# A change to a kernel

A Trainium2 kernel in Tile. Each change is traced through the code before it is run; then its result is given, and at the end why.

## The inputs

From the reference program:

~~~python
kernel_name = 'mk_macaron_d1_jaxref_r4_9d5a06'
~~~

The reference program's inputs, by name, type and shape:

~~~text
L0_attn_x: float32 [4, 1024, 256]
L0_attn_lnq_s: float32 [256]
L0_attn_lnq_b: float32 [256]
L0_attn_Wq: float32 [256, 1024]
L0_attn_bq: float32 [1024]
L0_attn_lnk_s: float32 [256]
L0_attn_lnk_b: float32 [256]
L0_attn_Wk: float32 [256, 1024]
L0_attn_bk: float32 [1024]
L0_attn_lnv_s: float32 [256]
L0_attn_lnv_b: float32 [256]
L0_attn_Wv: float32 [256, 1024]
L0_attn_bv: float32 [1024]
L0_attn_Wo: float32 [1024, 256]
L0_attn_bo: float32 [256]
L0_attn_lnm_s: float32 [256]
L0_attn_lnm_b: float32 [256]
L0_attn_W1: float32 [256, 512]
L0_attn_b1: float32 [512]
L0_attn_W2: float32 [512, 256]
L0_attn_b2: float32 [256]
L0_ffn_gate_W: float32 [256, 8]
L0_ffn_W1: float32 [8, 256, 128]
L0_ffn_b1: float32 [8, 128]
L0_ffn_W2: float32 [8, 128, 256]
L0_ffn_b2: float32 [8, 256]
L0_ffn_Ws1: float32 [256, 128]
L0_ffn_bs1: float32 [128]
L0_ffn_Ws2: float32 [128, 256]
L0_ffn_bs2: float32 [256]
L0_ffn_route_scale: float32 []
~~~

## The kernel

This version passes the check below. Parts that the changes do not touch are left out, as marked.

~~~python
import math
import concourse.bass as bass
import concourse.tile as tile
from concourse import mybir, bass_isa
from concourse.masks import make_identity
F32 = mybir.dt.float32
F16 = mybir.dt.float16
I32 = mybir.dt.int32
AF = mybir.ActivationFunctionType
ALU = mybir.AluOpType
AX = mybir.AxisListType
PSUM = bass.MemoryType.PSUM
P = 128
D = 256
S = 1024
NT = S // P
H = 16
HD = 64
NPAIR = H // 2
E = 8
HID = 128
MH = 512
EPS = 1e-5
CX = 4.0
CXA = 0.125
CQK = 2.0
AQK = CXA * CQK
CV = 256.0
AV = CXA * CV
CWO = 32.0
CW1 = 32.0
CG = 16.0
CW2 = 32.0
NOSYNC = mybir.DependencyInfo(mybir.DependencyClass.NoSync, mybir.DependencyReason.DATA)
ORDER = (8, 0, 1, 2, 3, 4, 5, 6, 7)
GP = ()
LP = ()
BC = 0
KEEP = 1
SPL = 1
OD = 4
TQ = 0
BXF = 1
BWQ = 1
QG = 'sync'
QO = 'sync'
JL = 0.3
BX = 2
AHEAD = 1
KW = 8
FILL = 0.75
JOBS = (0.35, 0.35, 0.35, 0.1)
BLD = 2
BU = 4
BGB = 2
BH = 1
BAT = 2
PR = (0, 200, 50)
XP = 1
AP_ = 1
SY = 3
OY = 0
MY = 0
GELU_C = 0.044715
PN = 1
RB = 1
BWO = 1
PLO = 8
HACT = (0, 0, 1)
NPT = 4
BPT = 3
BPK = 4
LT = 1
LV = 4
class Job:
    def __init__(self, prep, burst, second, after=None, dep=None):
        self.prep, self.burst, self.second = prep, burst, second
        self.after, self.dep, self.done = after, dep, False
class Kernel:
    def __init__(self, tc, a, nb):
        self.tc, self.nc, self.a, self.nb = tc, tc.nc, a, nb
        self.n = 0
        self.fill, self.owed = [], 0.0
        self.jobs, self.job_owed, self.runner, self.idle = [], 0.0, self.run_jobs(), True
        self.behind = None
        self.before, self.since, self.in_gelu = {}, {}, False
        self.held, self.kept = {}, []
        self.paced = []
    def tile(self, pool, shape, dt, tag, **kw):
        self.n += 1
        return pool.tile(shape, dt, tag=tag, name=f"{tag}_{self.n}", **kw)
    def S_(self):
        return self.tile(self.psS, [P, 1024], F32, "S")[:]
    def F_(self):
        return self.tile(self.psF, [P, 512], F32, "F")
    def run(self):
        tc = self.tc
        with tc.tile_pool(name="const", bufs=1) as self.cp, \
             tc.tile_pool(name="main", bufs=1) as self.mp, \
             tc.tile_pool(name="dram", bufs=1, space=bass.MemoryType.DRAM) as self.dp, \
             tc.tile_pool(name="psS", bufs=2, space=PSUM) as self.psS, \
             tc.tile_pool(name="psA", bufs=1, space=PSUM) as self.psA, \
             tc.tile_pool(name="psF", bufs=2, space=PSUM) as self.psF:
            self.x1d = [self.tile(self.dp, [S, D], F32, f"x1d{b}") for b in range(self.nb)]
            self.gd = self.tile(self.dp, [2 * self.nb, E, S], F32, "gd")
            self.av = self.tile(self.psA, [P, 4, P], F32, "av", bufs=2)
            self.xa, self.h, self.ln1, self.unbiased = {}, {}, {}, []
            with tc.tile_pool(name="setup", bufs=3) as self.sp:
# ... lines 109 to 121 left out
            with tc.tile_pool(name="att", bufs=1) as self.ap:
# ... lines 123 to 125 left out
                self.finish_jobs(self.last)
    def push(self, rank, g):
        at = len(self.fill)
        while at and self.fill[at - 1][0] > rank:
            at -= 1
        self.fill.insert(at, (rank, g))
        return g
    def pump(self, budget, job_budget):
        self.owed += budget
        while self.owed > 0 and self.fill:
            self.step()
        self.owed = min(self.owed, 1.0)
        self.job_owed += job_budget
        while self.job_owed > 0 and not (self.idle and not self.jobs):
            self.job_step()
        self.job_owed = min(self.job_owed, 1.0)
    def step(self):
        item = self.fill[0]
        c = next(item[1], None)
        if c is None:
            self.fill.remove(item)
        else:
            self.owed -= c
    def job_step(self):
        self.job_owed -= next(self.runner)
    def run_jobs(self):
        last = None
        def prep_next():
            if self.jobs and (self.jobs[0].dep is None or self.jobs[0].dep.done):
                next(self.jobs[0].prep, None)
        def end():
            nonlocal last
            if last is not None:
                for c in last.after() if last.after else ():
                    yield c
                last.done = True
                last = None
        while True:
# ... lines 164 to 172 left out
            hp = self.tile(self.mp, [P, 2, E + 1, 512], F16, "hp", bufs=BH)
# ... lines 174 to 182 left out
    def late(self, i, name):
        if name is not None:
            self.tc.add_manual_dep(i.ins, name, NOSYNC, reason="order")
    def tabled(self, out, in_, func, **kw):
        i = self.nc.scalar.activation(out, in_, func, **kw).ins
        gelu = func == AF.Gelu
        if gelu != self.in_gelu:
            self.before, self.since, self.in_gelu = self.since, {}, gelu
        for name in [self.since["last"]] if func != AF.Tanh and "last" in self.since else self.before.values():
            self.tc.add_manual_dep(i, name, NOSYNC, reason="table order")
        self.since[i.name if func == AF.Tanh else "last"] = i.name
    def drain(self, g=None):
        while self.fill and (g is None or any(x[1] is g for x in self.fill)):
            self.step()
    def finish_jobs(self, jobs):
        while not all(j.done for j in jobs):
            self.job_step()
    def finish(self, g):
        for _ in g:
            pass
    def split_w(self, src, scale, col, name, width):
        nc = self.nc
        C = src.shape[1]
        if name is None:
            hi = self.tile(self.sp, [P, C, width], F16, "sph", bufs=2)
            lo = self.tile(self.sp, [P, C, width], F16, "spl", bufs=2)
        else:
            hi = self.cp.tile([P, C, width], F16, tag=name + "h", name=name + "h")
            lo = self.cp.tile([P, C, width], F16, tag=name + "l", name=name + "l")
# ... lines 212 to 226 left out
        return hi, lo, go()
    def split_to(self, src, scale, col, dram, at):
        C, width = src.shape[1:]
        hi, lo, g = self.split_w(src, scale, col, None, width)
        yield from g
        for i, t in enumerate((hi, lo)):
            self.nc.sync.dma_start(dram[i, :, at:at + C * width].rearrange("p (c n) -> p c n", c=C), t[:])
    def split_now(self, *args):
        hi, lo, g = self.split_w(*args)
        for _ in g:
            pass
        return hi, lo
    def cols(self, ap, n, name):
        t = self.cp.tile([P, n], F32, tag=name, name=name)
        self.nc.sync.dma_start(t[:], ap.rearrange("(c p) -> p c", p=P), allow_slow_non_contiguous=True)
        return t
    def load_w(self, ap, c, width):
        t = self.tile(self.sp, [P, c, width], F32, "wload")
        self.nc.sync.dma_start(t[:], ap.rearrange("(c p) n -> p c n", p=P))
        return t
    def bias_cols(self, w, bcol, scale, base, name):
        nc = self.nc
        n = base.shape[1]
        out = self.cp.tile([P, n], F32, tag=name, name=name)
        ps = self.av[:, 0, :]
# ... lines 252 to 257 left out
        nc.vector.tensor_tensor(out[:], ps[:, :n], base[:], ALU.add)
        nc.vector.tensor_scalar(out[:], out[:], scale, None, ALU.mult)
        return out
    def row_bcast(self, ap, n, name):
        t = self.cp.tile([P, n], F32, tag=name, name=name)
        self.nc.sync.dma_start(t[:], ap.rearrange("(o n) -> o n", o=1).broadcast_to([P, n]))
        return t
    def setup_ffn(self):
        nc, a, cp = self.nc, self.a, self.cp
        self.ident = cp.tile([P, P], F32, tag="ident", name="ident")
        make_identity(nc, self.ident[:])
        gw = self.tile(self.sp, [P, 2, E], F32, "gwl", bufs=1)
        nc.sync.dma_start(gw[:], a["gW"].rearrange("(c p) n -> p c n", p=P))
        self.rs = self.row_bcast(a["rs"], 1, "rs")
        wf = self.tile(self.sp, [P, E + 1, 512], F32, "wf", bufs=1)
        for kc in range(2):
            nc.sync.dma_start(wf[:, :E, kc * HID:(kc + 1) * HID],
                              a["W1f"][:, kc * P:(kc + 1) * P, :].rearrange("e p h -> p e h"))
            nc.sync.dma_start(wf[:, E, kc * HID:(kc + 1) * HID], a["Ws1"][kc * P:(kc + 1) * P, :])
        self.b1 = cp.tile([P, E + 1], F32, tag="b1f", name="b1f")
        nc.sync.dma_start(self.b1[:, :E], a["b1f"].rearrange("e p -> p e"), allow_slow_non_contiguous=True)
        nc.sync.dma_start(self.b1[:, E:], a["bs1"].rearrange("(p o) -> p o", o=1), allow_slow_non_contiguous=True)
        nc.sync.dma_start(wf[:, :E, 2 * HID:], a["W2f"].rearrange("e p n -> p e n"))
        nc.sync.dma_start(wf[:, E, 2 * HID:], a["Ws2"])
        b2 = self.tile(self.sp, [E + 1, 1, D], F32, "b2f", bufs=1)
        nc.sync.dma_start(b2[:E, 0, :], a["b2f"])
        nc.sync.dma_start(b2[E:E + 1, 0, :], a["bs2"].rearrange("(o n) -> o n", o=1))
        self.gw = self.split_now(gw, CW1, None, "gw", E)
        self.rank = cp.tile([P, NT, E], F32, tag="rank", name="rank")
        nc.gpsimd.iota(self.rank[:], [[0, NT], [-1, E]], base=E, channel_multiplier=0,
                       allow_small_or_imprecise_dtypes=True)
        self.gth = cp.tile([E + 1, S], F16, tag="gth", name="gth")
        self.gtl = cp.tile([E + 1, S], F16, tag="gtl", name="gtl")
        nc.gpsimd.memset(self.gth[:], CG)
        nc.gpsimd.memset(self.gtl[:], 0.0)
        yield 0
        self.wfs = cp.tile([P, E + 1, 2, 512], F16, tag="wfs", name="wfs")
        for e in range(E + 1):
            self.late(nc.scalar.mul(self.wfs[:, e, 0, :], wf[:, e, :], CW1), self.held["hi"])
            nc.vector.scalar_tensor_tensor(self.wfs[:, e, 1, :], wf[:, e, :], CW1, self.wfs[:, e, 0, :],
                                           ALU.mult, ALU.subtract)
        self.b2h = cp.tile([E + 1, D], F16, tag="b2h", name="b2h")
        self.b2l = cp.tile([E + 1, D], F16, tag="b2l", name="b2l")
        nc.scalar.mul(self.b2h[:], b2[:, 0, :], CW2)
        nc.vector.scalar_tensor_tensor(self.b2l[:], b2[:, 0, :], CW2, self.b2h[:], ALU.mult, ALU.subtract)
    def setup_attention(self):
        nc, a, cp = self.nc, self.a, self.cp
        self.mk = cp.tile([1, 2, P], F16, tag="mk", name="mk")
        nc.gpsimd.memset(self.mk[:], 0.0)
        nc.gpsimd.memset(self.mk[:, 0, P - 1:P], -999.0)
        nc.gpsimd.memset(self.mk[:, 1, 0:1], 1.0)
        self.V = []
        for i in range(2):
            t = cp.tile([P, NT, 2, 129], F16, tag=f"V{i}", name=f"V{i}")
            nc.gpsimd.memset(t[:, :, :, 64:65], 1.0)
            self.V.append(t)
        yield 0
        self.wqd = self.tile(self.dp, [NPAIR, P, 3, 2, 2, P], F16, "wqd")
        self.bqkv = []
        for i, n in enumerate("qkv"):
            s = self.cols(a[f"ln{n}_s"], 2, f"ln{n}s")
            bc = self.cols(a[f"ln{n}_b"], 2, f"ln{n}b")
            base = self.cols(a[f"b{n}"], NPAIR, f"b{n}base")
            w = self.load_w(a[f"W{n}"], 2, H * HD)
            bias = self.bias_cols(w, bc, AQK if i < 2 else AV, base, f"bias{n}")
            yield 0
            hi, lo, g = self.split_w(w, CQK if i < 2 else CV, s, None, H * HD)
            yield from g
            for l, t in enumerate((hi, lo)):
                for kc in range(2):
                    nc.sync.dma_start(self.wqd[:, :, i, l, kc].rearrange("c p n -> p c n"),
                                      t[:, kc].rearrange("p (c n) -> p c n", c=NPAIR))
            self.bqkv.append(bias)
        self.wod = self.tile(self.dp, [2, P, 8 * D], F16, "wod")
        w = self.load_w(a["Wo"], 8, D)
        self.bo = self.row_bcast(a["bo"], D, "bo")
        bv = self.tile(self.sp, [P, NPAIR, P], F32, "bvb", bufs=1)
        nc.vector.tensor_copy(bv[:], self.bqkv[2][:].unsqueeze(2).to_broadcast([P, NPAIR, P]))
        ps = self.av[:, 2:4, :].rearrange("p a b -> p (a b)")
        for c in range(NPAIR):
            nc.tensor.matmul(ps, bv[:, c, :], w[:, c, :], start=(c == 0), stop=(c == NPAIR - 1))
        nc.vector.scalar_tensor_tensor(self.bo[:], ps, 1.0 / AV, self.bo[:], ALU.mult, ALU.add)
        yield from self.split_to(w, CWO, None, self.wod, 0)
        s = self.cols(a["lnm_s"], 2, "lnms")
        bc = self.cols(a["lnm_b"], 2, "lnmb")
        base = self.cols(a["b1"], 4, "b1base")
        w = self.load_w(a["W1"], 2, MH)
        self.mb1 = self.bias_cols(w, bc, 1.0, base, "mb1")
        hi, lo, g = self.split_w(w, CW1, s, "mw1", MH)
        yield from g
        self.mw1 = hi, lo
        w = self.load_w(a["W2"], 4, D)
        hi, lo, g = self.split_w(w, CW2, None, "mw2", D)
        yield from g
        self.mw2 = hi, lo
        self.mb2 = self.row_bcast(a["b2"], D, "mb2")
    def stats(self, x, mv, r, twice=False):
        nc = self.nc
        for t in range(4):
            st = self.tile(self.mp, [P, 6], F32, "bst", bufs=2)
            nc.vector.bn_stats(st[:], x[:, t, :])
            nc.vector.bn_aggr(mv[:, t, :], st[:])
            if t % 2:
                yield 0
        k = 2 if twice else 1
        v = self.tile(self.mp, [P, 4, 2], F32, "var", bufs=2)[:, :, :k]
        nc.vector.tensor_scalar(v[:, :, 0], mv[:, :, 1], EPS, None, ALU.add)
        if twice:
            nc.vector.scalar_tensor_tensor(v[:, :, 1], v[:, :, 0], EPS, mv[:, :, 1], ALU.mult, ALU.add)
        o = r[:, :, :k]
        u = self.tile(self.mp, [P, 4, 2], F32, "rsq", bufs=2)[:, :, :k]
        nc.vector.tensor_scalar(o.bitcast(I32), v.bitcast(I32), 1, None, ALU.logical_shift_right)
        nc.vector.tensor_scalar(o.bitcast(I32), o.bitcast(I32), -1, 0x5f3759df, ALU.mult, ALU.add)
        for _ in range(3):
            nc.vector.tensor_tensor(u, o, o, ALU.mult)
            nc.vector.scalar_tensor_tensor(u, u, -0.5, v, ALU.mult, ALU.mult)
            nc.vector.scalar_tensor_tensor(o, u, 1.5, o, ALU.add, ALU.mult)
        nc.vector.tensor_scalar(o[:, :, k - 1], o[:, :, k - 1], CXA if twice else CX, None, ALU.mult)
        yield 0
    def ln_tiles(self, name, bufs=2):
        return (self.tile(self.mp, [P, 4, 2], F32, name + "mv", bufs=bufs),
                self.tile(self.mp, [P, 4, 2], F32, name + "r", bufs=bufs))
    def transposed(self, x, mv, r, xt, dma):
        nc = self.nc
        for g in range(0, 4, 2):
            xn = self.tile(self.mp, [P, 2, D], F32, "ld", bufs=BLD)
            for t in range(2):
                i = g + t
                nc.vector.tensor_scalar(xn[:, t, :], x[:, i, :], mv[:, i, 0:1], r[:, i:i + 1],
                                        ALU.subtract, ALU.mult)
            if dma:
                st = self.tile(self.mp, [P, 2, 2, D], F16, "xs", bufs=2)
# ... lines 390 to 404 left out
    def half_tile(self):
        return self.tile(self.mp, [P, 4, 4, P], F16, "xF", bufs=BXF)
    def mm(self, *args, start, **kw):
        i = self.nc.tensor.matmul(*args, start=start, **kw).ins
        if start and self.behind is not None:
            self.tc.add_manual_dep(i, self.behind, NOSYNC, reason="pace")
    def mm3(self, out, wh, wl, xh, xl, first=True, last=True):
        mm = self.mm
        mm(out, wh, xh, start=first, stop=False)
        mm(out, wh, xl, start=False, stop=False)
        mm(out, wl, xh, start=False, stop=last)
    def router(self, xt, slot, half, burst):
# ... lines 417 to 419 left out
        ps = self.S_() if burst else self.F_()
# ... lines 421 to 425 left out
        def new(tag):
            return self.tile(wk, [P, n, E], F32, tag)[:]
        def new1(tag):
            return self.tile(wk, [P, n], F32, tag)[:]
# ... lines 430 to 460 left out
        for i in range(2):
            nc.vector.tensor_tensor(tops[i], tops[i], den, ALU.mult)
            nc.vector.tensor_tensor(ones[i], ones[i], tops[i].unsqueeze(2).to_broadcast([P, n, E]), ALU.mult)
        nc.vector.tensor_tensor(g, ones[0], ones[1], ALU.add)
        yield 0
        gt = self.tile(wk, [E, 512], F32, "ld", bufs=BLD)
        ps = self.S_() if burst else self.F_()
        for t in range(4):
            last = nc.tensor.transpose(ps[:E, t * P:(t + 1) * P], g[:, t, :], self.ident[:])
        self.held.setdefault("gates", last.ins.name)
        o = slice(half * 512, half * 512 + 512)
        nc.scalar.copy(gt[:], ps[:E, :512])
        getattr(nc, QO).dma_start(self.gd[slot, :, o], gt[:])
        nc.scalar.copy(self.gth[:E, o], gt[:])
        last = nc.vector.tensor_tensor(self.gtl[:E, o], gt[:], self.gth[:E, o], ALU.subtract)
        self.held.setdefault("router", last.ins.name)
        yield 0
    def ffn(self, x, slot, half, burst, after, dep=None):
        nc, wk = self.nc, self.mp
        mm = self.mm
        xt = None
        def prep():
            nonlocal xt
            mv, r = self.ln_tiles("f")
            yield from self.stats(x(), mv, r)
            xt = self.half_tile()
            yield from self.transposed(x(), mv, r[:, :, 0], xt, not burst)
            yield from self.router(xt, slot, half, burst)
        def burst(hp):
            hs = slice(half * 512, half * 512 + 512)
            for i, e in enumerate(ORDER):
                ps = self.F_()
                for kc in range(2):
                    ks = slice(kc * HID, (kc + 1) * HID)
                    self.mm3(ps[:].rearrange("p (t c) -> p t c", t=4), self.wfs[:, e, 0, ks], self.wfs[:, e, 1, ks],
                             xt[:, :, kc, :], xt[:, :, 2 + kc, :], first=(kc == 0), last=(kc == 1))
                u = self.tile(wk, [P, 512], F32, "u", bufs=BU)
                self.tabled(u[:], ps[:], AF.Gelu, bias=self.b1[:, e:e + 1], scale=1.0 / (CX * CW1))
                if e == E:
                    nc.scalar.mul(hp[:, 0, e], u[:], CG)
                    nc.vector.scalar_tensor_tensor(hp[:, 1, e], u[:], CG, hp[:, 0, e], ALU.mult, ALU.subtract)
                    continue
                gb = self.tile(wk, [P, 512], F32, "gb", bufs=BGB)
                getattr(nc, QG).dma_start(gb[:], self.gd[slot, e, hs].unsqueeze(0).broadcast_to([P, 512]))
                (nc.gpsimd if e in GP else nc.vector).tensor_tensor(u[:], u[:], gb[:], ALU.mult)
                nc.scalar.copy(hp[:, 0, e], u[:])
                (nc.gpsimd if e in LP else nc.vector).tensor_tensor(hp[:, 1, e], u[:], hp[:, 0, e], ALU.subtract)
            yield BC
        def second(t, hp):
            acc = self.F_()[:, :D]
            ts = slice(t * P, (t + 1) * P)
            tg = slice(half * 512 + t * P, half * 512 + (t + 1) * P)
            for n, e in enumerate(ORDER):
                wh, wl = self.wfs[:, e, 0, 256:], self.wfs[:, e, 1, 256:]
                self.mm3(acc, hp[:, 0, e, ts], hp[:, 1, e, ts], wh, wl, first=(n == 0), last=False)
                if (n + 1) % SY == 0 and n < E:
                    yield .325 * SY
            self.mm3(acc, self.gth[:, tg], self.gtl[:, tg], self.b2h[:], self.b2l[:], first=False)
            xs = x()[:, t, :]
            nc.vector.scalar_tensor_tensor(xs, acc, 0.5 / (CG * CW2), xs, ALU.mult, ALU.add)
            yield .325 * ((E + 1) % SY or SY)
        return Job(prep(), burst, second, after, dep)
    def half_of(self, a, half):
        return a[half * 512:half * 512 + 512].rearrange("(t p) d -> p t d", p=P)
    def load_x(self, b, half):
        x = self.tile(self.mp, [P, 4, D], F32, "x", bufs=BX)
        getattr(self.nc, QO).dma_start(x[:], self.half_of(self.a["x"][b], half))
        return x
    def front(self, b, xs=None):
# ... lines 530 to 532 left out
        def job(half):
            def x():
                if half not in xs:
                    xs[half] = self.load_x(b, half)
                return xs[half]
            def after():
                getattr(nc, QO).dma_start(self.half_of(self.x1d[b], half), x()[:])
                ln = self.ln_tiles("a", 6)
                self.ln1[b].append(ln)
                yield from self.stats(x(), *ln, True)
                if b == 0:
                    yield from self.front_ln(b, half, x())
            return self.ffn(x, 2 * b, half, b == 0, after=after)
        return [job(0), job(1)]
    def front_ln(self, b, half, x=None):
        nc, mp = self.nc, self.mp
        if half == 0:
            self.h[b] = self.tile(mp, [P, NT, D], F32, "h", bufs=2)
            self.xa[b] = self.tile(mp, [P, NT, 4, P], F16, "xA")
        hs = slice(half * 4, half * 4 + 4)
        h, xa = self.h[b][:, hs], self.xa[b][:, hs]
        if x is None:
            x = h
            getattr(nc, QO).dma_start(h, self.half_of(self.x1d[b], half))
        mv, r = self.ln1[b][half]
        yield from self.transposed(x, mv, r[:, :, 1], xa, b > 0)
        for t in range(4):
            nc.vector.tensor_scalar(h[:, t, :], x[:, t, :], mv[:, t, 0:1], r[:, t, 0:1], ALU.subtract, ALU.mult)
        self.unbiased.append(h)
        if b:
            self.add_bo()
        yield 0
    def add_bo(self):
        for h in self.unbiased:
            self.nc.gpsimd.tensor_tensor(h, h, self.bo[:].unsqueeze(1).to_broadcast([P, 4, D]), ALU.add)
        self.unbiased = []
    def project_qk(self, b, p):
        nc = self.nc
        xa = self.xa[b]
        if (b, p) not in self.wq:
            self.load_wq(b, p)
        w = self.wq[b, p]
        st = self.tile(self.ap, [P, 2, 2, S], F16, "qk", bufs=2)
        self.staged[b, p] = st
        for i in range(2):
            wh, wl, bias = w[:, i, 0], w[:, i, 1], self.bqkv[i]
            hi, lo = st[:, i, 0], st[:, i, 1]
            for g in range(2):
                o = slice(g * 512, g * 512 + 512)
                ps = self.F_()
                for kc in range(2):
                    self.mm3(ps[:].rearrange("p (t c) -> p t c", t=4), wh[:, kc], wl[:, kc],
                             xa[:, g * 4:g * 4 + 4, kc, :], xa[:, g * 4:g * 4 + 4, 2 + kc, :],
                             first=(kc == 0), last=(kc == 1))
                nc.scalar.activation(hi[:, o], ps[:], AF.Identity, bias=bias[:, p:p + 1], scale=1.0)
                nc.vector.scalar_tensor_tensor(lo[:, o], ps[:], bias[:, p:p + 1], hi[:, o], ALU.add, ALU.subtract)
                yield 1.3
    def load_wq(self, b, p):
        w = self.tile(self.mp, [P, 3, 2, 2, P], F16, "wq", bufs=BWQ)
        self.nc.sync.dma_start(w[:], self.wqd[p])
        self.wq[b, p] = w
    def stack(self, b, p, j):
        dma = self.nc.sync.dma_start
        st = self.staged[b, p]
        own, other = slice(j * 64, j * 64 + 64), slice(64 - j * 64, 128 - j * 64)
        AC = self.tile(self.ap, [P, 2, S], F16, "AC", bufs=2)
        dma(AC[own], st[own, :, 0])
        dma(AC[other], st[own].rearrange("p i l s -> p (i l) s")[:, 1:3])
        self.stacks[b, p, j] = AC[:, 0], AC[:, 1], st[own, 0, 0], st[own, 1, 1]
    def project_v(self, b, p):
        nc = self.nc
        xa = self.xa[b]
        V = self.V[(b * NPAIR + p) % 2]
        w = self.wq.pop((b, p))
        wh, wl = w[:, 2, 0], w[:, 2, 1]
        for g in range(2):
            ps = self.F_()
            for t in range(4):
                for kc in range(2):
                    self.mm3(ps[:, t * P:(t + 1) * P], xa[:, g * 4 + t, kc, :], xa[:, g * 4 + t, 2 + kc, :], wh[:, kc], wl[:, kc],
                             first=(kc == 0), last=(kc == 1))
            src = ps[:].rearrange("p (t j d) -> p t j d", t=4, j=2)
            vs = V[:, g * 4:g * 4 + 4]
            nc.scalar.copy(vs[:, :, :, 0:64], src)
            nc.vector.tensor_tensor(vs[:, :, :, 65:129], src, vs[:, :, :, 0:64], ALU.subtract)
            yield 1.4
    def att_transposed(self, b, p, att):
        nc = self.nc
        st = self.tile(self.ap, [P, 2, S], F16, "pk", bufs=BPK)
        av = att[:].rearrange("p t d -> p (t d)")
        nc.scalar.copy(st[:, 0], av)
        (nc.gpsimd if AP_ else nc.vector).tensor_tensor(st[:, 1], av, st[:, 0], ALU.subtract)
        aT = self.tile(self.ap, [P, 2, S], F16, "aT", bufs=BAT)
        nc.sync.dma_start_transpose(aT[:].rearrange("p i (t c) -> p (i t) c", c=P), st[:].rearrange("p i k -> p (i k)"))
        self.aT[b, p] = aT[:, 0], aT[:, 1]
        yield 0.3
    def scores(self, i):
        nc, ap = self.nc, self.ap
        mm = nc.tensor.matmul
        b, p, j, t = self.chunks[i]
        A, C, qh, kl = self.stacks[b, p, j]
        qs = slice(t * P, (t + 1) * P)
        ps = self.S_()
        for h in range(2):
            hs = slice(h * 512, h * 512 + 512)
            mm(ps[:, hs], A[:, qs], C[:, hs], start=True, stop=False, skip_group_check=True)
            if t == 0 and h:
                mm(ps[:, S - P:], self.mk[:, 1, :], self.mk[:, 0, :], start=False, stop=False, skip_group_check=True)
            mi = mm(ps[:, hs], qh[:, qs], kl[:, hs], start=False, stop=True, skip_group_check=True)
        self.paced.append(mi.ins.name)
        mx = self.tile(ap, [P, 1], F32, "mx", bufs=4)
        nc.vector.tensor_reduce(mx[:], ps, AX.X, ALU.max, negate=True)
        pt = self.tile(ap, [P, S], F32, "pt", bufs=BPT)
        self.tabled(pt[:], ps, AF.Exp, bias=mx[:], scale=1.0)
        self.live[i] = pt
    def turned(self, i):
        nc = self.nc
        pt = self.live[i]
        pk = self.tile(self.ap, [P, 2, S], F16, "pk", bufs=BPK)
        if HACT[i % len(HACT)]:
            nc.scalar.copy(pk[:, 0], pt[:])
        else:
            nc.vector.tensor_copy(pk[:, 0], pt[:])
        s = PLO * P
        if PLO:
            nc.gpsimd.tensor_tensor(pk[:, 1, :s], pt[:, :s], pk[:, 0, :s], ALU.subtract)
        if PLO < NT:
            nc.vector.tensor_tensor(pk[:, 1, s:], pt[:, s:], pk[:, 0, s:], ALU.subtract)
        pT = self.tile(self.ap, [P, 2 * NT, P], F16, "pT", bufs=NPT)
        nc.sync.dma_start_transpose(pT[:], pk[:].rearrange("p i k -> p (i k)"))
        self.live[i] = pT
    def values(self, i):
        nc, ap = self.nc, self.ap
        mm = nc.tensor.matmul
        b, p, j, t = self.chunks[i]
        pT = self.live.pop(i)
        V = self.V[(b * NPAIR + p) % 2]
        first = t % 3 == 0
        if first:
            self.avt = self.tile(self.psA, [P, 3, 129], F32, "av", bufs=2)
            if t == 0:
                self.raw = self.tile(ap, [P, NT, 129], F32, "raw", bufs=RB)
        o = self.avt[:, t % 3, :]
        for k in range(NT):
            mm(o, pT[:, k, :], V[:, k, j, :], start=(k == 0 and first), stop=False, skip_group_check=True)
            mm(o[:, 0:65], pT[:, NT + k, :], V[:, k, j, 0:65], start=False, stop=(k == NT - 1), skip_group_check=True)
        if t == 0 and j == 0:
            self.att[b, p] = self.tile(ap, [P, NT, P], F32, "at")
        raw = self.raw
        if t % 3 == 2 or t == NT - 1:
            nc.scalar.copy(raw[:, t - t % 3:t + 1], self.avt[:, :t % 3 + 1])
        if t == NT - 1:
            rc = self.tile(ap, [P, NT], F32, "rc", bufs=2)
            nc.vector.reciprocal(rc[:], raw[:, :, 64])
            nc.gpsimd.tensor_tensor(raw[:, :, 0:64], raw[:, :, 0:64], raw[:, :, 65:129], ALU.add)
            nc.vector.tensor_tensor(self.att[b, p][:, :, j * 64:j * 64 + 64], raw[:, :, 0:64],
                                    rc[:].unsqueeze(2).to_broadcast([P, NT, 64]), ALU.mult)
    def attention(self):
        self.staged, self.stacks, self.aT, self.live, self.att, self.wq = {}, {}, {}, {}, {}, {}
        self.chunks = [(b, p, j, t) for b in range(self.nb) for p in range(NPAIR) for j in range(2)
                       for t in range(NT)]
        N = len(self.chunks)
        self.finish(self.project_qk(0, 0))
        self.finish(self.project_v(0, 0))
        self.stack(0, 0, 0)
        fronts, backs = dict(enumerate(self.fronts)), {}
        self.owed = self.job_owed = 0.0
        for k in range(2 if AHEAD else 1, min(3, self.nb)):
            self.jobs += fronts[k]
        later = []
        for i in range(N + LV):
            if i < N:
                b, p, j, t = self.chunks[i]
                nxt = (b, p + 1) if p + 1 < NPAIR else (b + 1, 0)
                more = nxt[0] < self.nb
                if j == 0 and t == 0:
                    if p + 1 == NPAIR and more:
                        self.finish_jobs(fronts[b + 1])
                        if b - 1 in backs:
                            self.finish_jobs(backs[b - 1])
                        self.push(1, self.front_ln(b + 1, 0))
                        self.push(1, self.front_ln(b + 1, 1))
                if j == 0 and t == 1:
                    self.stack(b, p, 1)
                if j == 0 and t == TQ and more:
                    qk = self.push(1, self.project_qk(*nxt))
                if j == 1 and t == 0 and more and BWQ > 1:
                    after = (nxt[0], nxt[1] + 1) if nxt[1] + 1 < NPAIR else (nxt[0] + 1, 0)
                    if after[0] < self.nb:
                        self.load_wq(*after)
                if j == 0 and t == 6 and more:
                    pv = self.push(3, self.project_v(*nxt))
                if j == 1 and t == 2 and more:
                    self.drain(qk)
                    self.stack(*nxt, 0)
                if j == 1 and t == NT - 1 and more:
                    self.drain(pv)
            if 0 <= i - LT < N:
                with self.tc.high_priority(offset=PR[0]):
                    self.turned(i - LT)
            if i < N:
                with self.tc.high_priority(offset=PR[1]):
                    self.scores(i)
            self.behind = self.paced[max(0, min(i, N - 1) - KW)]
            self.pump(FILL, JOBS[b % len(JOBS)] if more else JL)
            if 0 <= i - LV < N:
                b, p, j, t = self.chunks[i - LV]
                with self.tc.high_priority(offset=PR[2]):
                    self.values(i - LV)
                if t == NT - 1 and j == 1:
                    self.push(2, self.att_transposed(b, p, self.att.pop((b, p))))
                    if p % 2:
                        later.append((i + OD, b, p))
            if later and (i >= later[0][0] or i == N + LV - 1):
                _, b, p = later.pop(0)
                self.push(2, self.outproj(b, p - 1))
                if p == NPAIR - 1:
                    backs[b] = self.back(b)
                    self.push(2, self.queue(backs[b], b))
                    if b + 3 < self.nb:
                        fronts[b + 3] = self.front(b + 3)
                        self.push(2, self.queue(fronts[b + 3]))
    def outproj(self, b, p):
        nc, mp = self.nc, self.mp
        h = self.h[b]
        w = self.tile(mp, [P, 2, 2, D], F16, "wo", bufs=BWO)
# ... lines 759 to 772 left out
    def queue(self, jobs, b=None):
        if b == self.nb - 2:
            self.kept = jobs[-KEEP:]
            jobs = jobs[:-KEEP]
        elif b == self.nb - 1 and self.kept:
            jobs = jobs[:2] + self.kept + jobs[2:]
        self.jobs += jobs
        yield 0
    def back(self, b):
        nc, mp = self.nc, self.mp
        h = self.h[b]
        burst = b == self.nb - 1
        def half_h(half):
            return lambda: h[:, half * 4:half * 4 + 4]
        def after(half):
            getattr(nc, QO).dma_start(self.half_of(self.a["out"][b], half), half_h(half)())
            yield 0
        m = [self.mlp(b, half, half_h(half)(), burst) for half in range(2)]
        self.last = [self.ffn(half_h(half), 2 * b + 1, half, burst, lambda half=half: after(half), m[half])
                     for half in range(2)]
        return m + self.last
    def mlp(self, b, half, h, burst):
        nc, mp = self.nc, self.mp
# ... lines 796 to 798 left out
        def prep():
# ... lines 800 to 804 left out
            for g in range(0, 4, 2):
                y = self.tile(mp, [P, 2, D], F32, "ld", bufs=BLD)
# ... lines 807 to 811 left out
        def burst(hp):
            for c in range(4):
# ... lines 814 to 818 left out
                u = self.tile(mp, [P, 512], F32, "u", bufs=BU)
                v = self.tile(mp, [P, 512], F32, "u", bufs=BU)
# ... lines 821 to 828 left out
        def second(t, hp):
            acc = self.F_()[:, :D]
            ts = slice(t * P, (t + 1) * P)
            for c in range(4):
                self.mm3(acc, hp[:, 0, c, ts], hp[:, 1, c, ts], w2h[:, c, :], w2l[:, c, :],
                         first=(c == 0), last=(c == 3))
            hv = h[:, t, :]
            nc.vector.scalar_tensor_tensor(hv, acc, 1.0 / (CG * CW2), hv, ALU.mult, ALU.add)
            yield 1.3
        return Job(prep(), burst, second)
_MAP = {"x": "L0_attn_x", "gW": "L0_ffn_gate_W", "W1f": "L0_ffn_W1", "b1f": "L0_ffn_b1", "W2f": "L0_ffn_W2",
# ... lines 840 to 844 left out
def kernel(**inputs):
# ... lines 846 to 850 left out
    for short, name in _MAP.items():
# ... lines 852 to 855 left out
        aps[short] = nc.dram_tensor(f"in_{name}_dram", v.shape, mybir.dt.from_np(v.dtype), kind="ExternalInput").ap()
    shape = arrays["in_L0_attn_x_dram"].shape
    aps["out"] = nc.dram_tensor("out_0_dram", shape, F32, kind="ExternalOutput").ap()
# ... lines 859 to 863 left out
~~~

## The check

Each version is built for the chip and then run in the instruction-level simulator with its race detector on. The run must end, and the outputs must be finite and agree with the reference within bounds. A version can fail by a data race, a semaphore race, a deadlock, NaN or inf, wrong values, a read of memory that it has not written, or a refusal by the build. The simulator fills memory that was never written with NaN and refuses most reads of bytes that still belong to an earlier tile. Tile gives a tile its slot at its first write; tiles of one tag take their slots in the order in which the code first writes them, while other ready work may be reordered; a deadlock over slots is found when the kernel is built.

## Change 1, to the kernel above

~~~diff
--- before.py
+++ after.py
@@ -52,7 +52,7 @@
 JOBS = (0.35, 0.35, 0.35, 0.1)
 BLD = 2
 BU = 4
-BGB = 2
+BGB = 4
 BH = 1
 BAT = 2
 PR = (0, 200, 50)
@@ -65,13 +65,14 @@
 PN = 1
 RB = 1
 BWO = 1
-PLO = 8
-HACT = (0, 0, 1)
-NPT = 4
+HACT = (1,)
 BPT = 3
 BPK = 4
 LT = 1
-LV = 4
+LV = 3
+NV = 3
+LM = 6
+CM = 256.0
 class Job:
     def __init__(self, prep, burst, second, after=None, dep=None):
         self.prep, self.burst, self.second = prep, burst, second
@@ -269,6 +270,8 @@
         gw = self.tile(self.sp, [P, 2, E], F32, "gwl", bufs=1)
         nc.sync.dma_start(gw[:], a["gW"].rearrange("(c p) n -> p c n", p=P))
         self.rs = self.row_bcast(a["rs"], 1, "rs")
+        self.mhalf = cp.tile([P, 4, 2], F32, tag="mhalf", name="mhalf")
+        nc.gpsimd.memset(self.mhalf[:], -0.5)
         wf = self.tile(self.sp, [P, E + 1, 512], F32, "wf", bufs=1)
         for kc in range(2):
             nc.sync.dma_start(wf[:, :E, kc * HID:(kc + 1) * HID],
@@ -286,28 +289,39 @@
         self.rank = cp.tile([P, NT, E], F32, tag="rank", name="rank")
         nc.gpsimd.iota(self.rank[:], [[0, NT], [-1, E]], base=E, channel_multiplier=0,
                        allow_small_or_imprecise_dtypes=True)
-        self.gth = cp.tile([E + 1, S], F16, tag="gth", name="gth")
-        self.gtl = cp.tile([E + 1, S], F16, tag="gtl", name="gtl")
-        nc.gpsimd.memset(self.gth[:], CG)
-        nc.gpsimd.memset(self.gtl[:], 0.0)
+        self.gt3 = cp.tile([P, S], F16, tag="gt3", name="gt3")
+        self.b23 = cp.tile([P, D], F16, tag="b23", name="b23")
+        nc.gpsimd.memset(self.gt3[:], 0.0)
+        nc.gpsimd.memset(self.b23[:], 0.0)
+        for r in (0, 64):
+            nc.gpsimd.memset(self.gt3[r:r + E + 1, :], CG)
         yield 0
         self.wfs = cp.tile([P, E + 1, 2, 512], F16, tag="wfs", name="wfs")
         for e in range(E + 1):
             self.late(nc.scalar.mul(self.wfs[:, e, 0, :], wf[:, e, :], CW1), self.held["hi"])
             nc.vector.scalar_tensor_tensor(self.wfs[:, e, 1, :], wf[:, e, :], CW1, self.wfs[:, e, 0, :],
                                            ALU.mult, ALU.subtract)
-        self.b2h = cp.tile([E + 1, D], F16, tag="b2h", name="b2h")
-        self.b2l = cp.tile([E + 1, D], F16, tag="b2l", name="b2l")
-        nc.scalar.mul(self.b2h[:], b2[:, 0, :], CW2)
-        nc.vector.scalar_tensor_tensor(self.b2l[:], b2[:, 0, :], CW2, self.b2h[:], ALU.mult, ALU.subtract)
+        b2h = self.b23[:E + 1]
+        nc.scalar.mul(b2h, b2[:, 0, :], CW2)
+        nc.scalar.mul(self.b23[32:32 + E + 1], b2[:, 0, :], CW2)
+        nc.vector.scalar_tensor_tensor(self.b23[64:64 + E + 1], b2[:, 0, :], CW2, b2h, ALU.mult, ALU.subtract)
     def setup_attention(self):
         nc, a, cp = self.nc, self.a, self.cp
-        self.mk = cp.tile([1, 2, P], F16, tag="mk", name="mk")
+        self.mk = cp.tile([P, 2, P], F16, tag="mk", name="mk")
         nc.gpsimd.memset(self.mk[:], 0.0)
-        nc.gpsimd.memset(self.mk[:, 0, P - 1:P], -999.0)
-        nc.gpsimd.memset(self.mk[:, 1, 0:1], 1.0)
+        nc.gpsimd.memset(self.mk[0:1, 0, P - 1:P], -999.0)
+        nc.gpsimd.memset(self.mk[0:1, 1, 0:1], 1.0)
+        self.low = []
+        for j in range(2):
+            t = cp.tile([P, 2, S], F16, tag=f"low{j}", name=f"low{j}")
+            r = 64 - 64 * j
+            nc.gpsimd.memset(t[r:r + 64], 0.0)
+            nc.gpsimd.memset(t[r:r + 1, 1, :], CM)
+            nc.sync.dma_start(t[r + 1:r + 2, 1, S - P:], self.mk[0:1, 0, :])
+            nc.sync.dma_start(t[r + 1:r + 2, 0, 0:P], self.mk[0:1, 1, :])
+            self.low.append(t)
         self.V = []
-        for i in range(2):
+        for i in range(NV):
             t = cp.tile([P, NT, 2, 129], F16, tag=f"V{i}", name=f"V{i}")
             nc.gpsimd.memset(t[:, :, :, 64:65], 1.0)
             self.V.append(t)
@@ -361,18 +375,12 @@
                 yield 0
         k = 2 if twice else 1
         v = self.tile(self.mp, [P, 4, 2], F32, "var", bufs=2)[:, :, :k]
-        nc.vector.tensor_scalar(v[:, :, 0], mv[:, :, 1], EPS, None, ALU.add)
+        c = 1.0 if twice else CX
+        nc.gpsimd.tensor_scalar(v[:, :, 0], mv[:, :, 1], EPS, 1.0 / c ** 2, ALU.add, ALU.mult)
         if twice:
-            nc.vector.scalar_tensor_tensor(v[:, :, 1], v[:, :, 0], EPS, mv[:, :, 1], ALU.mult, ALU.add)
-        o = r[:, :, :k]
-        u = self.tile(self.mp, [P, 4, 2], F32, "rsq", bufs=2)[:, :, :k]
-        nc.vector.tensor_scalar(o.bitcast(I32), v.bitcast(I32), 1, None, ALU.logical_shift_right)
-        nc.vector.tensor_scalar(o.bitcast(I32), o.bitcast(I32), -1, 0x5f3759df, ALU.mult, ALU.add)
-        for _ in range(3):
-            nc.vector.tensor_tensor(u, o, o, ALU.mult)
-            nc.vector.scalar_tensor_tensor(u, u, -0.5, v, ALU.mult, ALU.mult)
-            nc.vector.scalar_tensor_tensor(o, u, 1.5, o, ALU.add, ALU.mult)
-        nc.vector.tensor_scalar(o[:, :, k - 1], o[:, :, k - 1], CXA if twice else CX, None, ALU.mult)
+            nc.gpsimd.tensor_scalar(v[:, :, 1], mv[:, :, 1], (1.0 + EPS) / CXA ** 2, EPS ** 2 / CXA ** 2,
+                                    ALU.mult, ALU.add)
+        nc.gpsimd.tensor_tensor(r[:, :, :k], v, self.mhalf[:, :, :k], ALU.pow)
         yield 0
     def ln_tiles(self, name, bufs=2):
         return (self.tile(self.mp, [P, 4, 2], F32, name + "mv", bufs=bufs),
@@ -471,8 +479,9 @@
         o = slice(half * 512, half * 512 + 512)
         nc.scalar.copy(gt[:], ps[:E, :512])
         getattr(nc, QO).dma_start(self.gd[slot, :, o], gt[:])
-        nc.scalar.copy(self.gth[:E, o], gt[:])
-        last = nc.vector.tensor_tensor(self.gtl[:E, o], gt[:], self.gth[:E, o], ALU.subtract)
+        nc.scalar.copy(self.gt3[:E, o], gt[:])
+        nc.scalar.copy(self.gt3[64:64 + E, o], gt[:])
+        last = nc.vector.tensor_tensor(self.gt3[32:32 + E, o], gt[:], self.gt3[:E, o], ALU.subtract)
         self.held.setdefault("router", last.ins.name)
         yield 0
     def ffn(self, x, slot, half, burst, after, dep=None):
@@ -515,7 +524,7 @@
                 self.mm3(acc, hp[:, 0, e, ts], hp[:, 1, e, ts], wh, wl, first=(n == 0), last=False)
                 if (n + 1) % SY == 0 and n < E:
                     yield .325 * SY
-            self.mm3(acc, self.gth[:, tg], self.gtl[:, tg], self.b2h[:], self.b2l[:], first=False)
+            self.mm(acc, self.gt3[:, tg], self.b23[:], start=False, stop=True)
             xs = x()[:, t, :]
             nc.vector.scalar_tensor_tensor(xs, acc, 0.5 / (CG * CW2), xs, ALU.mult, ALU.add)
             yield .325 * ((E + 1) % SY or SY)
@@ -596,13 +605,16 @@
         st = self.staged[b, p]
         own, other = slice(j * 64, j * 64 + 64), slice(64 - j * 64, 128 - j * 64)
         AC = self.tile(self.ap, [P, 2, S], F16, "AC", bufs=2)
+        low = self.low[j]
+        parts = st[own].rearrange("p i l s -> p (i l) s")
         dma(AC[own], st[own, :, 0])
-        dma(AC[other], st[own].rearrange("p i l s -> p (i l) s")[:, 1:3])
-        self.stacks[b, p, j] = AC[:, 0], AC[:, 1], st[own, 0, 0], st[own, 1, 1]
+        dma(AC[other], parts[:, 1:3])
+        dma(low[own], parts[:, 0:4:3])
+        self.stacks[b, p, j] = AC, low
     def project_v(self, b, p):
         nc = self.nc
         xa = self.xa[b]
-        V = self.V[(b * NPAIR + p) % 2]
+        V = self.V[(b * NPAIR + p) % NV]
         w = self.wq.pop((b, p))
         wh, wl = w[:, 2, 0], w[:, 2, 1]
         for g in range(2):
@@ -626,24 +638,44 @@
         nc.sync.dma_start_transpose(aT[:].rearrange("p i (t c) -> p (i t) c", c=P), st[:].rearrange("p i k -> p (i k)"))
         self.aT[b, p] = aT[:, 0], aT[:, 1]
         yield 0.3
-    def scores(self, i):
+    def maxima(self, i):
         nc, ap = self.nc, self.ap
         mm = nc.tensor.matmul
-        b, p, j, t = self.chunks[i]
-        A, C, qh, kl = self.stacks[b, p, j]
+        b, p, j = self.heads[i // NT]
+        t = i % NT
+        AC, low = self.stacks[b, p, j]
         qs = slice(t * P, (t + 1) * P)
         ps = self.S_()
         for h in range(2):
             hs = slice(h * 512, h * 512 + 512)
-            mm(ps[:, hs], A[:, qs], C[:, hs], start=True, stop=False, skip_group_check=True)
-            if t == 0 and h:
-                mm(ps[:, S - P:], self.mk[:, 1, :], self.mk[:, 0, :], start=False, stop=False, skip_group_check=True)
-            mi = mm(ps[:, hs], qh[:, qs], kl[:, hs], start=False, stop=True, skip_group_check=True)
+            mm(ps[:, hs], AC[:, 0, qs], AC[:, 1, hs], start=True, stop=(h == 0 or t > 0), skip_group_check=True)
+        if t == 0:
+            mm(ps[:, S - P:], self.mk[:, 1, :], self.mk[:, 0, :], start=False, stop=True, skip_group_check=True)
+        if t % 4 == 0:
+            self.mx = self.tile(ap, [P, 4], F32, "mx", bufs=2)
+        nc.vector.tensor_reduce(self.mx[:, t % 4:t % 4 + 1], ps, AX.X, ALU.max, negate=True)
+        if t % 4 == 3:
+            tp = self.F_()
+            nc.tensor.transpose(tp[:4, :P], self.mx[:], self.ident[:])
+            row = self.tile(ap, [4, P], F16, "mrow", bufs=2)
+            nc.vector.tensor_scalar(row[:], tp[:4, :P], 1.0 / CM, None, ALU.mult)
+            r = 64 - 64 * j
+            to = low[r:r + 1, 0, (t - 3) * P:(t + 1) * P]
+            nc.sync.dma_start(to.rearrange("o (t c) -> o t c", c=P), row[:])
+    def scores(self, i):
+        nc, ap = self.nc, self.ap
+        mm = nc.tensor.matmul
+        AC, low = self.stacks[self.heads[i // 8]]
+        qs = slice(i % 8 // 4 * 512, i % 8 // 4 * 512 + 512)
+        ps = self.S_()
+        for c in range(2):
+            k = i % 4 * 2 + c
+            ks, o = slice(k * P, (k + 1) * P), ps[:, c * 512:c * 512 + 512]
+            mm(o, low[:, 1, ks], low[:, 0, qs], start=True, stop=False, skip_group_check=True)
+            mi = mm(o, AC[:, 1, ks], AC[:, 0, qs], start=False, stop=True, skip_group_check=True)
         self.paced.append(mi.ins.name)
-        mx = self.tile(ap, [P, 1], F32, "mx", bufs=4)
-        nc.vector.tensor_reduce(mx[:], ps, AX.X, ALU.max, negate=True)
         pt = self.tile(ap, [P, S], F32, "pt", bufs=BPT)
-        self.tabled(pt[:], ps, AF.Exp, bias=mx[:], scale=1.0)
+        self.tabled(pt[:], ps, AF.Exp)
         self.live[i] = pt
     def turned(self, i):
         nc = self.nc
@@ -653,80 +685,76 @@
             nc.scalar.copy(pk[:, 0], pt[:])
         else:
             nc.vector.tensor_copy(pk[:, 0], pt[:])
-        s = PLO * P
-        if PLO:
-            nc.gpsimd.tensor_tensor(pk[:, 1, :s], pt[:, :s], pk[:, 0, :s], ALU.subtract)
-        if PLO < NT:
-            nc.vector.tensor_tensor(pk[:, 1, s:], pt[:, s:], pk[:, 0, s:], ALU.subtract)
-        pT = self.tile(self.ap, [P, 2 * NT, P], F16, "pT", bufs=NPT)
-        nc.sync.dma_start_transpose(pT[:], pk[:].rearrange("p i k -> p (i k)"))
-        self.live[i] = pT
+        nc.gpsimd.tensor_tensor(pk[:, 1], pt[:], pk[:, 0], ALU.subtract)
+        self.live[i] = pk
     def values(self, i):
         nc, ap = self.nc, self.ap
         mm = nc.tensor.matmul
-        b, p, j, t = self.chunks[i]
-        pT = self.live.pop(i)
-        V = self.V[(b * NPAIR + p) % 2]
-        first = t % 3 == 0
-        if first:
-            self.avt = self.tile(self.psA, [P, 3, 129], F32, "av", bufs=2)
-            if t == 0:
-                self.raw = self.tile(ap, [P, NT, 129], F32, "raw", bufs=RB)
-        o = self.avt[:, t % 3, :]
-        for k in range(NT):
-            mm(o, pT[:, k, :], V[:, k, j, :], start=(k == 0 and first), stop=False, skip_group_check=True)
-            mm(o[:, 0:65], pT[:, NT + k, :], V[:, k, j, 0:65], start=False, stop=(k == NT - 1), skip_group_check=True)
-        if t == 0 and j == 0:
-            self.att[b, p] = self.tile(ap, [P, NT, P], F32, "at")
-        raw = self.raw
-        if t % 3 == 2 or t == NT - 1:
-            nc.scalar.copy(raw[:, t - t % 3:t + 1], self.avt[:, :t % 3 + 1])
-        if t == NT - 1:
-            rc = self.tile(ap, [P, NT], F32, "rc", bufs=2)
-            nc.vector.reciprocal(rc[:], raw[:, :, 64])
-            nc.gpsimd.tensor_tensor(raw[:, :, 0:64], raw[:, :, 0:64], raw[:, :, 65:129], ALU.add)
-            nc.vector.tensor_tensor(self.att[b, p][:, :, j * 64:j * 64 + 64], raw[:, :, 0:64],
-                                    rc[:].unsqueeze(2).to_broadcast([P, NT, 64]), ALU.mult)
+        b, p, j = self.heads[i // 8]
+        half, n = i % 8 // 4, i % 4
+        pk = self.live.pop(i)
+        V = self.V[(b * NPAIR + p) % NV]
+        if n == 0:
+            self.avt = self.tile(self.psA, [P, 4, P], F32, "av", bufs=2)
+        for t in range(4):
+            o = self.avt[:, t]
+            for c in range(2):
+                ps = slice(c * 512 + t * P, c * 512 + (t + 1) * P)
+                v = V[:, n * 2 + c, j, :]
+                mm(o[:, 0:65], pk[:, 0, ps], v[:, 0:65], start=(n == 0 and c == 0 and t == 0), stop=False,
+                   skip_group_check=True)
+                mm(o[:, 0:64], pk[:, 0, ps], v[:, 65:129], start=False, stop=False, skip_group_check=True)
+                mm(o[:, 0:65], pk[:, 1, ps], v[:, 0:65], start=False, stop=(n == 3 and c == 1), skip_group_check=True)
+        if n == 3:
+            if j == 0 and half == 0:
+                self.att[b, p] = self.tile(ap, [P, NT, P], F32, "at")
+            rc = self.tile(ap, [P, 4], F32, "rc", bufs=2)
+            nc.vector.reciprocal(rc[:], self.avt[:, :, 64])
+            nc.vector.tensor_tensor(self.att[b, p][:, half * 4:half * 4 + 4, j * 64:j * 64 + 64], self.avt[:, :, 0:64],
+                                    rc[:].unsqueeze(2).to_broadcast([P, 4, 64]), ALU.mult)
     def attention(self):
         self.staged, self.stacks, self.aT, self.live, self.att, self.wq = {}, {}, {}, {}, {}, {}
-        self.chunks = [(b, p, j, t) for b in range(self.nb) for p in range(NPAIR) for j in range(2)
-                       for t in range(NT)]
-        N = len(self.chunks)
-        self.finish(self.project_qk(0, 0))
-        self.finish(self.project_v(0, 0))
-        self.stack(0, 0, 0)
+        pairs = [(b, p) for b in range(self.nb) for p in range(NPAIR)]
+        self.heads = [(b, p, j) for b, p in pairs for j in range(2)]
+        N = len(self.heads) * 8
         fronts, backs = dict(enumerate(self.fronts)), {}
         self.owed = self.job_owed = 0.0
+        later = []
+        qk, pv = {}, {}
+        def ahead(i):
+            q, s = divmod(i, 16)
+            if q < len(pairs):
+                b, p = pairs[q]
+                if s == 0:
+                    if p == 0 and b > 0:
+                        self.finish_jobs(fronts[b])
+                        if b - 2 in backs:
+                            self.finish_jobs(backs[b - 2])
+                        self.push(1, self.front_ln(b, 0))
+                        self.push(1, self.front_ln(b, 1))
+                    qk[q] = self.push(1, self.project_qk(b, p))
+                    pv[q] = self.push(1, self.project_v(b, p))
+                if s == 15:
+                    self.drain(pv[q])
+            q, s = divmod(i - 16, 16)
+            if 0 <= q < len(pairs):
+                if s in (0, 8):
+                    self.stack(*pairs[q], s // 8)
+            m = i - 17
+            if 0 <= m < N:
+                with self.tc.high_priority(offset=PR[1]):
+                    self.maxima(m)
+        A = 17 + LM
+        for i in range(A):
+            if i == 1:
+                self.drain(pv[0])
+            ahead(i)
         for k in range(2 if AHEAD else 1, min(3, self.nb)):
             self.jobs += fronts[k]
-        later = []
         for i in range(N + LV):
             if i < N:
-                b, p, j, t = self.chunks[i]
-                nxt = (b, p + 1) if p + 1 < NPAIR else (b + 1, 0)
-                more = nxt[0] < self.nb
-                if j == 0 and t == 0:
-                    if p + 1 == NPAIR and more:
-                        self.finish_jobs(fronts[b + 1])
-                        if b - 1 in backs:
-                            self.finish_jobs(backs[b - 1])
-                        self.push(1, self.front_ln(b + 1, 0))
-                        self.push(1, self.front_ln(b + 1, 1))
-                if j == 0 and t == 1:
-                    self.stack(b, p, 1)
-                if j == 0 and t == TQ and more:
-                    qk = self.push(1, self.project_qk(*nxt))
-                if j == 1 and t == 0 and more and BWQ > 1:
-                    after = (nxt[0], nxt[1] + 1) if nxt[1] + 1 < NPAIR else (nxt[0] + 1, 0)
-                    if after[0] < self.nb:
-                        self.load_wq(*after)
-                if j == 0 and t == 6 and more:
-                    pv = self.push(3, self.project_v(*nxt))
-                if j == 1 and t == 2 and more:
-                    self.drain(qk)
-                    self.stack(*nxt, 0)
-                if j == 1 and t == NT - 1 and more:
-                    self.drain(pv)
+                b = self.heads[i // 8][0]
+            ahead(i + A)
             if 0 <= i - LT < N:
                 with self.tc.high_priority(offset=PR[0]):
                     self.turned(i - LT)
@@ -734,13 +762,13 @@
                 with self.tc.high_priority(offset=PR[1]):
                     self.scores(i)
             self.behind = self.paced[max(0, min(i, N - 1) - KW)]
-            self.pump(FILL, JOBS[b % len(JOBS)] if more else JL)
+            self.pump(FILL, JOBS[b % len(JOBS)] if i < N - 16 else JL)
             if 0 <= i - LV < N:
-                b, p, j, t = self.chunks[i - LV]
+                b, p, j = self.heads[(i - LV) // 8]
                 with self.tc.high_priority(offset=PR[2]):
                     self.values(i - LV)
-                if t == NT - 1 and j == 1:
-                    self.push(2, self.att_transposed(b, p, self.att.pop((b, p))))
+                if (i - LV) % 8 == 7 and j == 1:
+                    self.push(0, self.att_transposed(b, p, self.att.pop((b, p))))
                     if p % 2:
                         later.append((i + OD, b, p))
             if later and (i >= later[0][0] or i == N + LV - 1):
~~~

### Trace

1. The hunks in order.
- Constants: BGB 2 to 4 (tag "gb"), HACT always 1, PLO and NPT gone, LV 4 to 3, NV, LM and CM new.
- setup_ffn: `mhalf` new; `gth`/`gtl` become `gt3` [128, 1024]; `b2h`/`b2l` become `b23` [128, 256].
- setup_attention: `mk` on 128 partitions, `low0`/`low1` [128, 2, 1024], three V tiles.
- stats: the Newton loop becomes GpSimd `pow`. router and ffn.second use `gt3` and `b23`.
- stack: a third DMA, into `low[own]`. New `maxima` (tags S, F, mx, mrow); `scores` computes transposed scores.
- turned: no DMA transpose, tag "pT" gone. values: "av" as [P, 4, P], tag "raw" gone.
- attention: new `ahead`; att_transposed pushed at rank 0.

2. gt3 and b23. Does any row hold the wrong factor? Rows 0..8 hold gates high and CG, rows 32..39 the low part, row 40 zero, rows 64..72 gates high and CG again. `b23` holds b2 high at 0..8 and 32..40, b2 low at 64..72, zero elsewhere. One K=128 matmul gives hi·hi + lo·hi + hi·lo, the three products of the old `mm3`. Both tiles are memset whole before, so no unwritten row is read. Starts are 0, 32, 64; the two SBUF inputs of each subtraction start at partition 0, which meets the quadrant rule the Trainium skill gives for VectorE.

3. stats. With `twice` false, v = (var+EPS)/CX², and v^-0.5 = CX/sqrt(var+EPS). With `twice`, v1 = (var(1+EPS)+EPS²)/CXA², which is the old (var+EPS)·EPS+var with the factor folded in. Column 0 keeps factor 1, as before, since only column k-1 was scaled. The operands are all SBUF, legal for GpSimd. `mhalf` is memset before the first yield of setup_ffn, beside `ident`, `rank` and `gw`; the first call order is in lines 109 to 121, left out.

4. low. For j=0, own = 0:64 and r = 64. `parts[:, 0:4:3]` selects q high and k low. Row 64 of plane 1 is CM=256, and row 64 of plane 0 receives -max/256 from `maxima`. Row 65 carries -999 at key 1023 and 1 at query 0; the rest is zero. `mm(o, low[:, 1, ks], low[:, 0, qs], ...)` therefore gives k_lo·q_hi - max + mask, and the AC matmul adds k_hi·(q_hi+q_lo). The total is the old sum, transposed. Is the F16 rounding of the maximum harmful? The same shift multiplies every key of one query, so it cancels in the division by column 64. For j=1, own = 64:128 and r = 0, symmetric.

5. Who writes row r before `scores` reads it? `ahead(i + A)` with A=23 makes `maxima(m)` run at main trip m-6. scores(16q+8j) reads queries 0..511, filled by the DMA at t=3, trip 16q+8j-3. scores(+4) reads 512..1023, filled at t=7, trip 16q+8j+1. For the first head, trips 0..22 of the early loop run maxima 0..5, trip 0 of the main loop runs maxima(6), and trip 1 maxima(7), before scores(4). The reads follow in code order, and Tile adds the waits.

6. Does `low[j]`, one buffer, get overwritten too soon? stack(q, j) runs at main trip 16q+8j-7; the last scores of the same j in pair q-1 is 16q+8j-9. AC has two slots, and head k reuses that of head k-2, last read at scores(8k-9), while its stack is at 8k-7. Closed. V: project_v(q) is pushed at trip 16q-23, and the last values of pair q-3 is at 16q-30, so NV=3 suffices.

7. `row` to `low`: the DMA goes from [4, 128] to [1, 4, 128], 512 elements each, F16 on both sides, so no cast on the sync queue. Partition 0..3 of `row` lands at columns t·128, the wanted order. Whether the builder accepts the extra unit dim is not shown.

8. maxima in PSUM. Bank 0 and bank 1 each get one start=True matmul; at t=0 the mask adds into bank 1 columns with bits set. `self.mx` has four columns written by t%4 = 0..3, all before the transpose at 3. Banks: S 2×2, av 2, F 2, total 8.

9. values. `start=(n == 0 and c == 0 and t == 0)` clears the whole bank's bits; for t=1..3 the first write finds bits clear and overwrites, which the Trainium skill's PSUM page states. The lo product on 0:64 follows the write of 0:65, so it adds. Column 64 gets only the ones column times hi and lo of P. pk columns c·512+t·128 match the key chunk n·2+c. VectorE reads one PSUM input; `rc` is in SBUF.

10. Slot order of "at" (one slot). drain(pv[0]) at early trip 1 takes owed to -8.0 (5.2 + 2.8). After pumps 0..7 it is -2.0; draining pair 1 at trip 8 gives -10.0. att_transposed for pair 0 is pushed at 18; owed reaches +0.5 at pump 21, so it runs there. The next "at" is written at values(19), trip 22. In time.

11. Rank 0 against aT (two slots). Pair 1 ends at trip 34, so outproj(0) is pushed at 38 with rank 2, behind pair 4's projections pushed at 41. att_transposed for pair 2 is pushed at 50 and runs near 52, before outproj has stepped. Does its aT wait close a cycle? The DMA into the third aT waits for later-written matmuls of outproj; those read aT 0 and 1 and their pace edge is on older scores. Neither scores, turned nor the projections need the third aT. The blocked transposition holds one of four "pk" slots (two after pair 3), and the others still rotate. outproj is mostly left out, so its cost is not known, but nothing printed makes it wait on the third aT. No cycle found, with the least margin here.

12. Space. Permanent pools grow by V 4128, low 8192, gb 4096 and about 500 small bytes, less about 2.5 KiB. The att pool loses pT 16384 and raw 4128. During setup the att pool is absent, and the setup pool's printed tiles total near 64 KiB, against an old att pool near 84 KiB. The peak does not rise.

13. Weights. `wq` has one slot: project_qk and project_v share rank 1, first in first out, so each pop precedes the next load. front_ln(b) is pushed in front of project_qk(b), after project_v of the previous pair was pushed, so xA keeps its order.

14. Weighing: no certain fault emerged. The riskiest accesses are the row DMA into `low`, closed by the trip -3 against trip 0 count in step 5, and the early aT allocation, which has no printed cycle. Residual risk is builder acceptance of the DMA shape and `pow`, and slots around outproj. The forecast is a pass.

Verdict before the run: it passes the check (chance of passing: 68 in 100).

### Result

The version passed the check. It also gave the right result on a Trainium2 chip.

## Why change 1 passed

A near version deadlocked:

~~~text
DeadlockException: Deadlock detected!
Tile wo_858_5413 (needed by I-5414, InstDMACopy from kernel.py::794) is waiting for a slot of tag 'wo' of pool 'main' (bufs=1); all of that tag's slots are held by wo_692_4387.
Tile at_447_2886 (needed by I-2890, InstTensorTensor from kernel.py::720) is waiting for a slot of tag 'at' of pool 'att' (bufs=1); all of that tag's slots are held by at_331_2118.
Tile wq_597_3773 (needed by I-3774, InstDMACopy from kernel.py::602) is waiting for a slot of tag 'wq' of pool 'main' (bufs=1); all of that tag's slots are held by wq_522_3256.
[cut]
~~~

From that version to this one (the hunks that bear on the fault; 8 others are left out):

~~~diff
--- before.py
+++ after.py
@@ -697,27 +696,21 @@
         V = self.V[(b * NPAIR + p) % NV]
         if n == 0:
-            self.avt = [self.tile(self.psA, [P, 2, 129], F32, "av", bufs=2) for _ in range(2)]
-            if half == 0:
-                self.raw = self.tile(ap, [P, NT, 129], F32, "raw", bufs=RB)
+            self.avt = self.tile(self.psA, [P, 4, P], F32, "av", bufs=2)
         for t in range(4):
-            o = self.avt[t // 2][:, t % 2, :]
+            o = self.avt[:, t]
             for c in range(2):
                 ps = slice(c * 512 + t * P, c * 512 + (t + 1) * P)
                 v = V[:, n * 2 + c, j, :]
-                mm(o, pk[:, 0, ps], v, start=(n == 0 and c == 0 and t % 2 == 0), stop=False, skip_group_check=True)
-                mm(o[:, 0:65], pk[:, 1, ps], v[:, 0:65], start=False, stop=(n == 3 and c == 1),
+                mm(o[:, 0:65], pk[:, 0, ps], v[:, 0:65], start=(n == 0 and c == 0 and t == 0), stop=False,
                    skip_group_check=True)
-        raw = self.raw
+                mm(o[:, 0:64], pk[:, 0, ps], v[:, 65:129], start=False, stop=False, skip_group_check=True)
+                mm(o[:, 0:65], pk[:, 1, ps], v[:, 0:65], start=False, stop=(n == 3 and c == 1), skip_group_check=True)
         if n == 3:
-            for c in range(2):
-                nc.scalar.copy(raw[:, half * 4 + c * 2:half * 4 + c * 2 + 2], self.avt[c][:])
-        if i % 8 == 7:
-            if j == 0:
+            if j == 0 and half == 0:
                 self.att[b, p] = self.tile(ap, [P, NT, P], F32, "at")
-            rc = self.tile(ap, [P, NT], F32, "rc", bufs=2)
-            nc.vector.reciprocal(rc[:], raw[:, :, 64])
-            nc.gpsimd.tensor_tensor(raw[:, :, 0:64], raw[:, :, 0:64], raw[:, :, 65:129], ALU.add)
-            nc.vector.tensor_tensor(self.att[b, p][:, :, j * 64:j * 64 + 64], raw[:, :, 0:64],
-                                    rc[:].unsqueeze(2).to_broadcast([P, NT, 64]), ALU.mult)
+            rc = self.tile(ap, [P, 4], F32, "rc", bufs=2)
+            nc.vector.reciprocal(rc[:], self.avt[:, :, 64])
+            nc.vector.tensor_tensor(self.att[b, p][:, half * 4:half * 4 + 4, j * 64:j * 64 + 64], self.avt[:, :, 0:64],
+                                    rc[:].unsqueeze(2).to_broadcast([P, 4, 64]), ALU.mult)
     def attention(self):
         self.staged, self.stacks, self.aT, self.live, self.att, self.wq = {}, {}, {}, {}, {}, {}
@@ -776,5 +769,5 @@
                     self.values(i - LV)
                 if (i - LV) % 8 == 7 and j == 1:
-                    self.push(2, self.att_transposed(b, p, self.att.pop((b, p))))
+                    self.push(0, self.att_transposed(b, p, self.att.pop((b, p))))
                     if p % 2:
                         later.append((i + OD, b, p))
~~~

It holds because of `self.push(0, self.att_transposed(...))`. Tag "at" has one slot, released only after `att_transposed` reads the old tile. That routine also needs a "pk" slot, and tiles of a tag are first written in code order. If its code came after the next "at" write, later `turned` tiles could fill "pk", `values` would wait for "at", and the reader that frees "at" would stand behind them.

By the printed costs, pair 0's `att_transposed` is pushed at trip 18. At rank 0 it runs in the pump of trip 21. The next "at" write is in `values(19)`, trip 22.

The near version pushed it with rank 2, behind rank 1 projections. With this version's constants and `ahead` (the near version's own are not printed), pair 2's were queued at trip 9 and drained at trip 24; pair 3's came in front at trip 25. The near version's next "at" write, at `i % 8 == 7`, was by the same count at trip 26, so the reader was still queued. Its message names that wait: at_447_2886 needs the slot "held by at_331_2118". The wo and wq waits likely follow; "pk" may be in the cut part. The new `half == 0` write is four trips earlier, yet rank 0 still precedes it. The rule comes from the check's slot text and the message.

The trace in hindsight. The forecast was right. Step 10 decided it: owed -2.0, then -10.0, positive at pump 21, against the write in trip 22; the recount agrees, and the margin is one trip. One figure in step 12 is misplaced: the "about 500 small bytes" are mainly `mrow` (two slots of 256 bytes), which is in the att pool, and of the new small tiles only `mhalf`, 32 bytes, is permanent; its conclusion on the peak stands. Step 10 did not name the "pk" link that turns a late reader into a cycle, and step 14 ranked `low` and aT above this place.

The result settles the doubts on the row DMA's shape, `pow` on GpSimd and the third aT. Steps 3, 11 and 12 leaned on left-out lines: the setup order, the cost of `outproj`, and unseen tiles.

To carry over. When a one-slot tile is read by a queued generator, count the trip at which that generator is emitted against the trip of the tag's next first write, with its rank and the budget owed, and check which other slots the reader itself needs.
